# A change to a kernel

A Trainium2 kernel in raw Bass. Each change is traced through the code before it is run; then its result is given, and at the end why.

## The inputs

From the reference program:

~~~python
kernel_name = 'mk_conv_preact_d2_conv_nchw256_r2_c597e8'
~~~

The reference program's inputs, by name, type and shape:

~~~text
x: float32 [4, 128, 112, 112]
L0_conv_ln_gamma: float32 [128]
L0_conv_ln_beta: float32 [128]
L0_conv_w_qkv: float32 [384, 128]
L0_conv_b_qkv: float32 [384]
L0_conv_w_out: float32 [128, 128]
L0_conv_b_out: float32 [128]
L1_conv_Wqkv: float32 [128, 384]
L1_conv_bqkv: float32 [384]
L1_conv_dw_w: float32 [128, 1, 3, 3]
L1_conv_dw_b: float32 [128]
L1_conv_Wproj: float32 [128, 128]
L1_conv_bproj: float32 [128]
L1_conv_bn1_g: float32 [128]
L1_conv_bn1_b: float32 [128]
L1_conv_bn1_m: float32 [128]
L1_conv_bn1_v: float32 [128]
L1_conv_alpha1: float32 [1]
L1_conv_Wfc1: float32 [128, 1024]
L1_conv_bfc1: float32 [1024]
L1_conv_Wfc2: float32 [1024, 128]
L1_conv_bfc2: float32 [128]
L1_conv_bn2_g: float32 [128]
L1_conv_bn2_b: float32 [128]
L1_conv_bn2_m: float32 [128]
L1_conv_bn2_v: float32 [128]
L1_conv_alpha2: float32 [1]
~~~

## The kernel

This version passes the check below. Parts that the changes do not touch are left out, as marked.

~~~python
from contextlib import ExitStack
import numpy as np
import concourse.bass as bass
# ... lines 4 to 9 stand in the diff
P = 128
NIMG, C, H, W = 4, 128, 112, 112
HW = H * W
WIN, NH, HD = 8, 8, 16
STRIP_ROWS = WIN
STRIPS = H // STRIP_ROWS
STRIP = STRIP_ROWS * W
GROUP_PAIRS = (4, 3)
GROUP_FIRST = (0, 4)
GROUPS = 2 * STRIPS
QUADS = 4
VCOLS = 2 * (HD + 1)
BLOCK_ROWS = 4
BLOCK = BLOCK_ROWS * W
# ... lines 24 to 30 stand in the diff
GN_EPS, LN_EPS, BN_EPS = 1e-5, 1e-5, 1e-5
VEC = ["gamma", "beta", "bq", "bk", "bout", "dwb", "bproj", "g1", "b1", "m1", "v1", "a1", "bfc2",
       "g2", "b2", "m2", "v2", "a2", "mask_lo", "mask_hi", "bv", "blq"]
NVEC = len(VEC)
WMATS = ["wq", "wk", "wv", "wout", "lwq", "lwk", "lwv", "wproj"]
CMATS = ["ident", "gmat", "cmask", "bias_lk", "bias_lv"]
def build(nc, x_d, vec_d, fc1b_d, dw_d, wm_d, cm_d, w1_d, w2_d, sel_d, out_d):
    with ExitStack() as ctx:
        def sb(name, shape, dt=F32, stack=ctx):
            return stack.enter_context(nc.sbuf_tensor(name, shape, dt))
        def sem(name):
            return ctx.enter_context(nc.semaphore(name))
        ximg = sb("ximg", [P, HW])
        vec = sb("vec", [P, NVEC])
        fc1b = sb("fc1b", [P, NF])
# ... lines 46 to 55 stand in the diff
        par = sb("par", [P, 16])
        gstats = sb("gstats", [P, GROUPS, 6])
# ... lines 58 to 60 left out
        gcoef = sb("gcoef", [P, 4])
        ctxt = sb("ctxt", [P, P])
# ... lines 63 to 65 left out
        def v(name, n=1):
            k = VEC.index(name)
            return vec[:, k:k + n]
        def wmat(name):
            return wm[:, WMATS.index(name), :]
        def cmat(name):
            return cm[:, CMATS.index(name), :]
        PAR = ["bq_s", "bk_lo", "bk_hi", "s1", "B1", "cb", "s2", "B2", "r1", "r2"]
        def par_(name):
            k = PAR.index(name)
            return par[:, k:k + 1]
# ... lines 77 to 89 left out
        rden = sb("rden", [P, 2, 4, 8], F32, stack_b)
        oh = sb("oh", [P, 2, 512], F32, stack_b)
# ... lines 92 to 113 stand in the diff
        par_sq = sem("par_sq")
        par_chain = sem("par_chain")
        par_ready = sem("par_ready")
        cb_mm = sem("cb_mm")
        gst_ready = sem("gst_ready")
# ... lines 119 to 152 left out
        ot_ready = sem("ot_ready")
        out_mm = sem("out_mm")
# ... lines 155 to 176 stand in the diff
        y_ready = sem("y_ready")
        y_stored = [sem(f"y_stored{n}") for n in range(2)]
        NCONST = 8
        def windows(s, gg):
            w0, n = 2 * GROUP_FIRST[gg], 2 * GROUP_PAIRS[gg]
            a = ximg[:, bass.ds(s * STRIP, STRIP)]
# ... lines 183 to 186 left out
        def group_loop(eng, i, step, prologue, epilogue):
            prologue(i * GROUPS)
            def strip(s, g0):
                for gg in range(2):
                    def near(k, g=g0 + gg if g0 is not None else None):
                        return g is None or 0 <= g + k < GROUPS
                    step(i * GROUPS + s * 2 + gg, s, gg, near)
            strip(0, 0)
            with eng.Fori(1, STRIPS - 1) as s:
                strip(s, None)
# ... lines 197 to 238 stand in the diff
            for bb in range(2):
                sp.wait_ge(y_stored[bb], 16 * NIMG * STRIPS)
        @block.gpsimd
        def _(pool):
            g = nc.gpsimd
            g.memset(neghalf[:], -0.5).then_inc(ones_set, 1)
# ... lines 245 to 251 stand in the diff
            def gn_coef(n):
                pool.wait_ge(gvar_ready, n + 1)
                hold(pool)
                g.tensor_tensor(gcoef[:, 0:1], gdev[:, 1:2], neghalf[:, 0:1], ALU.pow).then_inc(grs_ready, 1)
                pool.wait_ge(grs_ready, n + 1)
                hold(pool)
# ... lines 258 to 270 left out
            def residual(G, s, gg):
# ... lines 272 to 274 left out
                g.tensor_tensor(xw, xw, by_window(ob[:, gg, :], gg), ALU.add).then_inc(x1_ready, 1)
            def step(G, s, gg, near):
                if near(-2):
                    residual(G - 2, s - 1, gg)
                if near(2):
                    ln_rstd(G + 2, gg)
            def epilogue(G0):
                for gg in range(2):
                    residual(G0 + GROUPS - 2 + gg, STRIPS - 1, gg)
# ... lines 284 to 300 stand in the diff
                act.wait_ge(xnt_mm, G + 1)
                a.activation(xn[:, gg, 0:n], bank[5][:, 0:n], ACT.Identity, bias=v("beta"),
                             scale=v("gamma")).then_inc(xn_ready, 1)
            def qk_evac(G, gg):
                n = P * GROUP_PAIRS[gg]
                act.wait_ge(q_mm, G + 1)
                for j in range(QUADS):
                    r = slice(32 * j, 32 * j + 32)
                    m = a.activation(qbd[r, gg, 0:n // 64, j, :],
                                     bank[4][r, 0:n].rearrange("p (w q) -> p w q", q=64), ACT.Identity,
                                     bias=par_("bq_s")[r], scale=float(HD) ** -0.5)
# ... lines 312 to 314 left out
                a.activation(kx[:, gg, 0:n // 64, 0, :], kp, ACT.Identity, bias=par_("bk_lo"),
                             scale=v("mask_lo"))
                a.activation(kx[:, gg, 0:n // 64, 1, :], kp, ACT.Identity, bias=par_("bk_hi"),
                             scale=v("mask_hi")).then_inc(k_ready, 1)
# ... lines 319 to 325 left out
            def ot_evac(G, gg):
                n = P * GROUP_PAIRS[gg]
                act.wait_ge(ot_mm, G + 1)
                a.activation(ot[:, gg, 0:n], bank[4][:, 0:n], ACT.Identity, bias=v("bv")).then_inc(ot_ready, 1)
# ... lines 330 to 338 left out
            def step(G, s, gg, near):
                if near(-2):
                    act.wait_ge(lnrs_ready, G + 1)
                    ob_evac(G - 2, gg)
                if near(1):
                    qk_evac(G + 1, 1 - gg)
                exps(G, gg)
                if near(2):
                    xn_evac(G + 2, gg)
                if near(-1):
                    ot_evac(G - 1, 1 - gg)
            def epilogue(G0):
                act.wait_ge(x1_ready, G0 + GROUPS - 2)
                ob_evac(G0 + GROUPS - 2, 0)
                ot_evac(G0 + GROUPS - 1, 1)
# ... lines 354 to 397 stand in the diff
            d.tensor_tensor(par_("bk_lo"), v("bk"), v("mask_lo"), ALU.mult)
# ... lines 399 to 405 stand in the diff
                    d.memset(vx[64 * s:64 * s + 64, b, :, :, c:c + 1], 1.0)
            dve.wait_ge(par_chain, 2)
            d.tensor_tensor(par_("r1"), par_("r1"), v("g1"), ALU.mult)
            d.tensor_tensor(par_("r2"), par_("r2"), v("g2"), ALU.mult).then_inc(par_chain, 1)
            dve.wait_ge(par_chain, 3)
            d.tensor_tensor(par_("B1"), v("m1"), par_("r1"), ALU.mult)
            d.tensor_tensor(par_("B2"), v("m2"), par_("r2"), ALU.mult)
            d.tensor_tensor(par_("s1"), par_("r1"), v("a1"), ALU.add)
            d.tensor_tensor(par_("s2"), par_("r2"), v("a2"), ALU.add).then_inc(par_chain, 1)
            dve.wait_ge(par_chain, 4)
            d.tensor_tensor(par_("B1"), v("b1"), par_("B1"), ALU.subtract)
# ... lines 417 to 422 stand in the diff
                hold(dve)
                d.bn_aggr(mv[:], gstats[:]).then_inc(gmv_ready, 1)
# ... lines 425 to 427 left out
                d.tensor_tensor(gdev[:, 0:1], mv[:, 0:1], gmv[:, 0:1], ALU.subtract).then_inc(gdev1, 1)
                dve.wait_ge(gdev1, n * 2 + 2)
                d.tensor_tensor(gdev[:, 0:1], gdev[:, 0:1], gdev[:, 0:1], ALU.mult).then_inc(gdev_ready, 1)
                dve.wait_ge(gvar_mm, n + 1)
                d.scalar_tensor_tensor(gdev[:, 1:2], bank[7][:, 2:3], GN_EPS, gmv[:, 1:2], ALU.add,
                                       ALU.add).then_inc(gvar_ready, 1)
            def gn_apply(G, s, gg):
                d.tensor_scalar(by_window(xg[:, gg, :], gg), windows(s, gg), gcoef[:, 0:1],
                                gcoef[:, 1:2], ALU.mult, ALU.add).then_inc(xg_ready, 1)
# ... lines 437 to 454 left out
            def v_evac(G, gg):
                n = GROUP_PAIRS[gg]
                dve.wait_ge(v_mm, G + 1)
                for w2 in range(2):
                    for s in range(2):
                        src = bank[4][64 * w2:64 * w2 + 64, 0:P * n]\
                            .rearrange("p (t j s d) -> p t j s d", j=QUADS, s=2, d=HD)[:, :, :, s, :]
                        dst = vx[64 * s:64 * s + 64, gg, w2:2 * n:2, :, (HD + 1) * s:(HD + 1) * s + HD]
# ... lines 463 to 479 left out
            def normalise(G, gg, h):
# ... lines 481 to 483 left out
                d.reciprocal(rden[:, gg, 2 * h:2 * h + k, :], src[:, :, :, HD]).then_inc(rden_ready, 1)
                dve.wait_ge(rden_ready, G * 2 + 1 + h)
                r = rden[:, gg, 2 * h:2 * h + k, :].unsqueeze(3).to_broadcast([P, k, 8, HD])
                dst = oh[:, gg, 2 * P * h:2 * P * h + P * k].rearrange("p (t e c) -> p t e c", e=8, c=HD)
                d.tensor_tensor(dst, src[:, :, :, 0:HD], r, ALU.mult).then_inc(oh_ready, 1)
# ... lines 489 to 497 left out
            def strip_stats(s, G):
                dve.wait_ge(x1_ready, G)
                for h in range(2):
                    src = ximg[:, bass.ds(s * STRIP + h * BLOCK, BLOCK)]
                    m = d.bn_stats(gstats[:, bass.ds(s * 2 + h, 1), :].rearrange("p a c -> p (a c)"), src)
                return m
            def step(G, s, gg, near):
                if near(2):
                    gn_apply(G + 2, s + 1, gg)
                maxima(G, gg)
                if near(-1):
                    normalise(G - 1, 1 - gg, 0)
                mt_evac(G, gg)
                if near(-1):
                    normalise(G - 1, 1 - gg, 1)
                if near(2):
                    ln_stats(G + 2, gg)
                if near(1):
                    cast_qk(G + 1, 1 - gg)
                if near(2):
                    ln_norm(G + 2, gg)
                if near(1):
                    v_evac(G + 1, 1 - gg)
                if gg == 1 and near(-2):
                    strip_stats(s - 1, G - 1)
            def epilogue(G0):
# ... lines 524 to 536 stand in the diff
                group_loop(dve, i, step, prologue, epilogue)
# ... lines 538 to 603 stand in the diff
                mm(bank[7][:, 0:2], cmat("gmat"), mv[:], start=True, stop=True).then_inc(gmean_mm, 1)
                pe.wait_ge(gdev_ready, n + 1)
                mm(bank[7][:, 2:3], cmat("gmat"), gdev[:, 0:1], start=True, stop=True).then_inc(gvar_mm, 1)
            def ln_transpose(G, gg):
                pe.wait_ge(xg_ready, G + 1)
                for t in range(GROUP_PAIRS[gg]):
                    m = tr(bank[5][:, P * t:P * t + P], xg[:, gg, P * t:P * t + P], cmat("ident"))
# ... lines 611 to 616 left out
            def project_q(G, gg):
                n = P * GROUP_PAIRS[gg]
                pe.wait_ge(xn_ready, G + 1)
                mm(bank[4][:, 0:n], wmat("wq"), xn[:, gg, 0:n], start=True, stop=True).then_inc(q_mm, 1)
            def project_k(G, gg):
                n = P * GROUP_PAIRS[gg]
                mm(bank[5][:, 0:n], wmat("wk"), xn[:, gg, 0:n], start=True, stop=True).then_inc(k_mm, 1)
# ... lines 624 to 663 left out
            def out_project(G, gg):
                n = P * GROUP_PAIRS[gg]
                pe.wait_ge(ot_ready, G + 1)
                mm(bank[5][:, 0:n], wmat("wout"), ot[:, gg, 0:n], start=True, stop=True).then_inc(out_mm, 1)
# ... lines 668 to 676 left out
            def step(G, s, gg, near):
                ng = 1 - gg
                if near(-1):
                    pe.wait_ge(prob_ready, G)
                score_rows(G, gg)
                if near(1):
                    pe.wait_ge(xn_ready, G + 2)
                if near(-2):
                    out_project(G - 2, gg)
                if near(1):
                    if not near(-2):
                        pe.wait_ge(v_ready, G + 1)
                    project_q(G + 1, ng)
                    if near(-2):
                        pe.wait_ge(ob_ready, G - 1)
                    project_k(G + 1, ng)
                if near(-1):
                    pe.wait_ge(prob_ready, G)
                    pe.wait_ge(v_ready, G)
                    if near(-2):
                        pe.wait_ge(oh_ready, G * 2 - 2)
                    attend(G - 1, ng, 0)
                if near(1):
                    pe.wait_ge(q_ready, G + 2)
                else:
                    pe.wait_ge(ot_ready, G - 1)
                transpose_maxima(G, gg)
                if near(-1):
                    attend(G - 1, ng, 1)
                if near(2):
                    pe.wait_ge(k_ready, G + 2)
                    ln_transpose(G + 2, gg)
                pe.wait_ge(mt_ready, G + 1)
                score_cols(G, gg, 0)
                if near(1):
                    project_v(G + 1, ng)
                score_cols(G, gg, 1)
                if near(2):
                    ln_back(G + 2, gg)
                if near(-1):
                    if near(1):
                        pe.wait_ge(v_ready, G + 2)
                    out_transpose(G - 1, ng)
# ... lines 720 to 728 left out
            with pe.Fori(0, NIMG) as i:
                group_norm(i * 2)
# ... lines 731 to 813 stand in the diff
    eye = np.eye(P, dtype=np.float32)
# ... lines 815 to 817 left out
    cmask = (head[:, None] == head[None, :]).astype(np.float32) * np.float32(HD ** -0.5)
# ... lines 819 to 823 left out
def kernel(**inputs):
# ... lines 825 to 827 left out
    eye, gmat, cmask, sel, mask_lo, mask_hi = _constants()
# ... lines 829 to 870 left out
~~~

## The check

Each version is built for the chip and then run in the instruction-level simulator with its race detector on. The run must end, and the outputs must be finite and agree with the reference within bounds. A version can fail by a data race, a semaphore race, a deadlock, NaN or inf, wrong values, a read of memory that it has not written, or a refusal by the build. The simulator fills memory that was never written with NaN and refuses most reads of bytes that still belong to an earlier tile. The race detector takes semaphore waits and drains, with what follows from them, as order. Queue order serves between TensorE's matmuls and transposes, except in the row-tile case below; on another engine it does not order a compute instruction's write after an earlier compute instruction's read, whatever the distance. It also counts as data races, when nothing orders them, two engines on one PSUM bank and 32-partition quadrant, reads included; two matmuls from different row tiles of one tiling mode into one bank and quadrant; and two Pool instructions in which different Q7 cores both read or both write the same 16 partitions, the cores being counted from each operand's start partition. A wait on an engine's compute instruction covers its earlier compute instructions. Most reads of SBUF or PSUM bytes last written under another tensor's name are refused, padding included.

## Change 1, to the kernel above

~~~diff
--- before.py
+++ after.py
@@ -4,6 +4,7 @@
 from concourse import mybir
 F32 = mybir.dt.float32
 BF16 = mybir.dt.bfloat16
+F32R = mybir.dt.float32r
 ALU = mybir.AluOpType
 ACT = mybir.ActivationFunctionType
 AX = mybir.AxisListType
@@ -24,7 +25,12 @@
 BLOCKS = H // BLOCK_ROWS
 CM = 1024
 NF = CM // P
+QUADS_D = BLOCKS // 4
+Q_AT = 3
+FC2_LAG = 4
+CTX_LAG = 2
 QW = W + 2
+RING = 4 * BLOCK_ROWS + 2
 KV_TILES = STRIP // P
 KV_CHUNKS = ((0, 2), (2, 2), (4, 2), (6, 1))
 TAPS = [(dy, dx) for dy in range(3) for dx in range(3)]
@@ -46,10 +52,12 @@
         dw = sb("dw", [P, 9])
         wm = sb("wm", [P, len(WMATS), P])
         cm = sb("cm", [P, len(CMATS), P])
-        w1 = sb("w1", [P, CM])
-        w2 = sb("w2", [P, NF, P])
+        w1s = [sb(f"w1_{n}", [P, CM], F32R) for n in ("hi", "lo")]
+        w2s = [sb(f"w2_{n}", [P, NF, P], F32R) for n in ("hi", "lo")]
+        lws = [sb(f"lw_{n}", [P, 3, P], F32R) for n in ("hi", "lo")]
+        mtaps = [sb(f"mtap_{n}", [P, 9, P], F32R) for n in ("hi", "lo")]
+        qring = [sb(f"qring_{n}", [P, RING, QW], F32R) for n in ("hi", "lo")]
         wp9 = sb("wp9", [P, 9, P])
-        mtap = sb("mtap", [P, 9, P])
         ident16 = sb("ident16", [P, P], BF16)
         sel16 = sb("sel16", [32, 16, P], BF16)
         neghalf = sb("neghalf", [P, 4])
@@ -92,22 +100,35 @@
         ot = sb("ot", [P, 2, 512], F32, stack_b)
         ob = sb("ob", [P, 2, 512], F32, stack_b)
         stack_b.close()
-        stack_c = ctx.enter_context(ExitStack())
-        qimg = sb("qimg", [P, (H + 2) * QW], F32, stack_c)
-        tst = sb("tst", [P, 2, STRIP], F32, stack_c)
-        kv = sb("kv", [P, 2, 2, 2, P], F32, stack_c)
-        krel = sb("krel", [P, 2, 2, P], F32, stack_c)
-        tb = sb("tb", [P, BLOCK], F32, stack_c)
-        zb = sb("zb", [P, BLOCK], F32, stack_c)
-        t1 = sb("t1", [P, 2, BLOCK], F32, stack_c)
-        hb = sb("hb", [P, NF, BLOCK], F32, stack_c)
-        sel_f = hb[0:32, :, :].rearrange("p a b -> p (a b)")[:, 0:16 * P]
-        z2 = sb("z2", [P, BLOCK], F32, stack_c)
-        z3 = sb("z3", [P, BLOCK], F32, stack_c)
-        yb = sb("yb", [P, 2, BLOCK], F32, stack_c)
+        stack_c = ExitStack()
+        tfull = sb("tfull", [P, 2, STRIP], F32, stack_c)
+        tsth = sb("tsth", [P, 2, STRIP], F32R, stack_c)
+        tstl = sb("tstl", [P, 2, STRIP], F32R, stack_c)
+        kv = sb("kv", [P, 4, 2, 2, P], F32, stack_c)
+        krel = sb("krel", [P, 4, 2, P], F32, stack_c)
+        stack_c.close()
+        stack_s = ExitStack()
+        w1f = sb("w1f", [P, CM], F32, stack_s)
+        w2f = sb("w2f", [P, NF, P], F32, stack_s)
+        sel_f = sb("sel_f", [32, 16 * P], F32, stack_s)
+        stack_s.close()
+        tf = sb("tf", [P, 4, BLOCK])
+        tbh = sb("tbh", [P, 2, BLOCK], F32R)
+        tbl = sb("tbl", [P, 2, BLOCK], F32R)
+        qf = sb("qf", [P, BLOCK])
+        zb = sb("zb", [P, BLOCK])
+        t1 = sb("t1", [P, 2, BLOCK])
+        t1h = sb("t1h", [P, BLOCK], F32R)
+        t1l = sb("t1l", [P, BLOCK], F32R)
+        hf = sb("hf", [P, 2, BLOCK])
+        hh = sb("hh", [P, NF, BLOCK], F32R)
+        hl = sb("hl", [P, NF, BLOCK], F32R)
+        z2 = sb("z2", [P, BLOCK])
+        z3 = sb("z3", [P, BLOCK])
+        yb = sb("yb", [P, 2, BLOCK])
         bank = [ctx.enter_context(nc.psum_tensor(f"bank{n}", [P, 512], F32)) for n in range(8)]
         consts_loaded = sem("consts_loaded")
-        x_loaded = sem("x_loaded")
+        x_loaded = [sem(f"x_loaded{n}") for n in range(2)]
         ones_set = sem("ones_set")
         waits_passed = sem("waits_passed")
         consts_cast = sem("consts_cast")
@@ -155,22 +176,34 @@
         ob_ready = sem("ob_ready")
         x1_ready = sem("x1_ready")
         pad_ready = sem("pad_ready")
-        tst_ready = sem("tst_ready")
+        tfull_ready = sem("tfull_ready")
+        tsth_ready = sem("tsth_ready")
+        tstl_ready = sem("tstl_ready")
+        tf_ready = sem("tf_ready")
+        tbh_ready = sem("tbh_ready")
+        tbl_ready = sem("tbl_ready")
         lq_mm = sem("lq_mm")
-        lq_ready = sem("lq_ready")
+        qh_ready = sem("qh_ready")
+        ql_ready = sem("ql_ready")
+        weights_hi = sem("weights_hi")
+        weights_lo = sem("weights_lo")
         kv_mm = sem("kv_mm")
         kv_ready = sem("kv_ready")
         krel_ready = sem("krel_ready")
         ctx_mm = sem("ctx_mm")
         ctxt_ready = sem("ctxt_ready")
         mtap_mm = sem("mtap_mm")
-        mtap_ready = sem("mtap_ready")
-        tb_ready = sem("tb_ready")
+        mtaph_ready = sem("mtaph_ready")
+        mtapl_ready = sem("mtapl_ready")
         conv_mm = sem("conv_mm")
         zb_ready = sem("zb_ready")
         t1_ready = sem("t1_ready")
+        t1h_ready = sem("t1h_ready")
+        t1s_ready = sem("t1s_ready")
         h_mm = sem("h_mm")
-        h_ready = sem("h_ready")
+        hf_ready = sem("hf_ready")
+        hh_ready = sem("hh_ready")
+        hl_ready = sem("hl_ready")
         ff_mm = sem("ff_mm")
         z2_ready = sem("z2_ready")
         t2_ready = sem("t2_ready")
@@ -197,42 +230,55 @@
             strip(STRIPS - 1, GROUPS - 2)
             epilogue(i * GROUPS)
         def block_loop(eng, i, step):
-            def strip(s):
-                for bb in range(2):
-                    step(i * BLOCKS + s * 2 + bb, s, s * 2 + bb, bb,
-                         isinstance(s, int) and s == STRIPS - 1 and bb == 1)
-            strip(0)
-            with eng.Fori(1, STRIPS - 1) as s:
-                strip(s)
-            strip(STRIPS - 1)
+            def four(h, b0):
+                for u in range(4):
+                    def near(k, b=b0 + u if b0 is not None else None):
+                        return b is None or 0 <= b + k < BLOCKS
+                    step(i * BLOCKS + h * 4 + u, h * 2 + u // 2, h * 4 + u, u, near)
+            four(0, 0)
+            with eng.Fori(1, QUADS_D - 1) as h:
+                four(h, None)
+            four(QUADS_D - 1, BLOCKS - 4)
+        def ring_rows(u):
+            return slice(1 + BLOCK_ROWS * u, 1 + BLOCK_ROWS * (u + 1))
+        def ring_copies(u, prev, after):
+            return ([(RING - 1, 0)] if u == 0 and prev else []) + \
+                   ([(0, BLOCK_ROWS - 1)] if u == 3 and after else [])
         def hold(eng):
             eng.sem_inc(waits_passed, 1)
         block = ctx.enter_context(nc.Block())
         @block.sync
         def _(sp):
             for dst, src in ((vec, vec_d), (fc1b, fc1b_d), (dw, dw_d), (wm, wm_d), (cm, cm_d),
-                             (w1, w1_d), (w2, w2_d), (sel_f, sel_d)):
-                sp.dma_start(dst[:] if dst is not sel_f else sel_f, src).then_inc(consts_loaded, 16)
+                             (w1f, w1_d), (w2f, w2_d), (sel_f, sel_d)):
+                sp.dma_start(dst[:], src).then_inc(consts_loaded, 16)
             for s in range(STRIPS):
+                if s >= 2:
+                    sp.wait_ge(x_loaded[s % 2], 16 * (s // 2))
                 sp.dma_start(ximg[:, s * STRIP:(s + 1) * STRIP],
-                             x_d[0, :, s * STRIP:(s + 1) * STRIP]).then_inc(x_loaded, 16)
+                             x_d[0, :, s * STRIP:(s + 1) * STRIP]).then_inc(x_loaded[s % 2], 16)
             def store(i, b, bb, B):
                 sp.wait_ge(y_ready, B + 1)
                 sp.dma_start(out_d[bass.ds(i, 1), :, bass.ds(b * BLOCK, BLOCK)].rearrange("a p n -> p (a n)"),
                              yb[:, bb, :]).then_inc(y_stored[bb], 16)
             with sp.Fori(0, NIMG - 1) as i:
-                def strip(s, last):
+                def strip(h, sp_, last):
+                    s = h * 2 + sp_
                     for bb in range(2):
                         store(i, s * 2 + bb, bb, i * BLOCKS + s * 2 + bb)
+                    sp.wait_ge(x_loaded[sp_], (i * (STRIPS // 2) + (STRIPS // 2) + h) * 16)
+                    hold(sp)
                     if last:
                         for bb in range(2):
                             sp.wait_ge(y_stored[bb], (i + 1) * (16 * STRIPS))
                     sp.dma_start(ximg[:, bass.ds(s * STRIP, STRIP)],
                                  x_d[bass.ds(i + 1, 1), :, bass.ds(s * STRIP, STRIP)]
-                                 .rearrange("a p n -> p (a n)")).then_inc(x_loaded, 16)
-                with sp.Fori(0, STRIPS - 1) as s:
-                    strip(s, False)
-                strip(STRIPS - 1, True)
+                                 .rearrange("a p n -> p (a n)")).then_inc(x_loaded[sp_], 16)
+                with sp.Fori(0, STRIPS // 2 - 1) as h:
+                    strip(h, 0, False)
+                    strip(h, 1, False)
+                strip(STRIPS // 2 - 1, 0, False)
+                strip(STRIPS // 2 - 1, 1, True)
             with sp.Fori(0, STRIPS) as s:
                 for bb in range(2):
                     store(NIMG - 1, s * 2 + bb, bb, (NIMG - 1) * BLOCKS + s * 2 + bb)
@@ -245,7 +291,9 @@
             g.memset(vx[:], 0.0).then_inc(ones_set, 1)
             g.memset(mx[:], 0.0).then_inc(ones_set, 1)
             g.memset(qbd[:], 0.0).then_inc(ones_set, 1)
-            pool.wait_ge(ones_set, 4)
+            for q in qring:
+                g.memset(q[:].bitcast(F32), 0.0).then_inc(ones_set, 1)
+            pool.wait_ge(ones_set, 6)
             pool.wait_ge(par_sq, 2)
             g.tensor_tensor(par_("r1"), par_("s1"), neghalf[:, 0:1], ALU.pow).then_inc(par_chain, 1)
             g.tensor_tensor(par_("r2"), par_("s2"), neghalf[:, 0:1], ALU.pow).then_inc(par_chain, 1)
@@ -284,17 +332,26 @@
             with pool.Fori(0, NIMG) as i:
                 gn_coef(i * 2)
                 group_loop(pool, i, step, prologue, epilogue)
-                pool.wait_ge(x1_ready, (i + 1) * GROUPS)
-                hold(pool)
-                qv = qimg[:].rearrange("p (r c) -> p r c", c=QW)
-                g.memset(qv[:, 0:1, :], 0.0)
-                g.memset(qv[:, H + 1:H + 2, :], 0.0)
-                g.memset(qv[:, 1:H + 1, 0:1], 0.0)
-                g.memset(qv[:, 1:H + 1, QW - 1:QW], 0.0).then_inc(pad_ready, 1)
                 gn_coef(i * 2 + 1)
+                with pool.Fori(0, STRIPS // 2) as h:
+                    for sp in range(2):
+                        pool.wait_ge(tsth_ready, i * STRIPS + h * 2 + sp + 1)
+                        g.tensor_tensor(tstl[:, sp, :], tfull[:, sp, :], tsth[:, sp, :].bitcast(F32),
+                                        ALU.subtract).then_inc(tstl_ready, 1)
+                for row, b in ((RING - 1, BLOCKS - 5), (0, BLOCKS - 4)):
+                    pool.wait_ge(conv_mm, i * BLOCKS + b + 1)
+                    hold(pool)
+                    for q in qring:
+                        m = g.memset(q[:, row, :].bitcast(F32), 0.0)
+                    m.then_inc(pad_ready, 1)
         @block.scalar
         def _(act):
             a = nc.scalar
+            act.wait_ge(consts_loaded, 16 * NCONST)
+            a.activation(w1s[0][:], w1f[:], ACT.Copy)
+            a.activation(w2s[0][:], w2f[:], ACT.Copy)
+            a.activation(lws[0][:], wm[:, WMATS.index("lwq"):WMATS.index("lwq") + 3, :], ACT.Copy)\
+                .then_inc(weights_hi, 1)
             act.wait_ge(par_ready, 1)
             def xn_evac(G, gg):
                 n = P * GROUP_PAIRS[gg]
@@ -354,44 +411,77 @@
                 ob_evac(G0 + GROUPS - 1, 1)
             with act.Fori(0, NIMG) as i:
                 group_loop(act, i, step, prologue, epilogue)
-                act.wait_ge(pad_ready, i + 1)
-                def krel_evac(K, cc, n):
-                    act.wait_ge(kv_ready, K + 1)
-                    a.activation(krel[:, cc % 2, 0:n, :], kv[:, cc % 2, 0:n, 0, :], ACT.Relu)\
-                        .then_inc(krel_ready, 1)
-                def strip_c(s, first):
-                    for bb in range(2):
-                        B = i * BLOCKS + s * 2 + bb
-                        act.wait_ge(lq_mm, B + 1)
-                        rows = qimg[:, bass.ds((s * 2 + bb) * (BLOCK_ROWS * QW) + QW, BLOCK_ROWS * QW)]
-                        a.activation(rows.rearrange("p (r c) -> p r c", c=QW)[:, :, 1:W + 1],
-                                     bank[4 + bb][:, 0:BLOCK].rearrange("p (r c) -> p r c", c=W),
-                                     ACT.Relu, bias=v("blq")).then_inc(lq_ready, 1)
+                def high_strip(s, sp):
+                    act.wait_ge(tfull_ready, i * STRIPS + s + 1)
+                    a.activation(tsth[:, sp, :], tfull[:, sp, :], ACT.Copy).then_inc(tsth_ready, 1)
+                def strip_c(s):
                     for cc, (_, n) in enumerate(KV_CHUNKS):
                         K = (i * STRIPS + s) * len(KV_CHUNKS) + cc
-                        if not (first and cc < 2):
-                            act.wait_ge(ctx_mm, K - 1)
-                        krel_evac(K, cc, n)
-                strip_c(0, True)
-                with act.Fori(1, STRIPS) as s:
-                    strip_c(s, False)
+                        act.wait_ge(kv_ready, K + 1)
+                        a.activation(krel[:, cc, 0:n, :], kv[:, cc, 0:n, 0, :], ACT.Relu)\
+                            .then_inc(krel_ready, 1)
+                high_strip(0, 0)
+                with act.Fori(0, STRIPS // 2 - 1) as h:
+                    high_strip(h * 2 + 1, 1)
+                    strip_c(h * 2)
+                    high_strip(h * 2 + 2, 0)
+                    strip_c(h * 2 + 1)
+                high_strip(STRIPS - 1, 1)
+                strip_c(STRIPS - 2)
+                strip_c(STRIPS - 1)
+                def tb_high(B, u):
+                    act.wait_ge(tf_ready, B + 1)
+                    a.activation(tbh[:, u % 2, :], tf[:, u, :], ACT.Copy).then_inc(tbh_ready, 1)
+                def q_high(B, u, prev=True, after=True):
+                    act.wait_ge(lq_mm, B + 1)
+                    if prev:
+                        act.wait_ge(ql_ready, B)
+                    a.activation(qf[:], bank[5][:, 0:BLOCK], ACT.Relu, bias=v("blq"))
+                    rows = bank[5][:, 0:BLOCK].rearrange("p (r c) -> p r c", c=W)
+                    for ring, row in ring_copies(u, prev, after):
+                        a.activation(qring[0][:, ring, 1:W + 1], rows[:, row, :], ACT.Relu, bias=v("blq"))
+                    a.activation(qring[0][:, ring_rows(u), 1:W + 1], rows, ACT.Relu, bias=v("blq"))\
+                        .then_inc(qh_ready, 1)
+                def hidden(B, j):
+                    H = B * NF + j
+                    act.wait_ge(h_mm, H + 1)
+                    if j >= 2:
+                        act.wait_ge(hl_ready, H - 1)
+                    a.activation(hf[:, j % 2, :], bank[j % 4][:, 0:BLOCK], ACT.Gelu,
+                                 bias=fc1b[:, j:j + 1]).then_inc(hf_ready, 1)
+                    act.wait_ge(hf_ready, H + 1)
+                    a.activation(hh[:, j, :], hf[:, j % 2, :], ACT.Copy).then_inc(hh_ready, 1)
+                def t1_high(B):
+                    act.wait_ge(zb_ready, B + 1)
+                    a.activation(t1h[:], zb[:], ACT.Identity, bias=par_("B1"), scale=par_("s1"))\
+                        .then_inc(t1h_ready, 1)
+                def step_d(B, s, b, u, near):
+                    if near(2):
+                        tb_high(B + 2, (u + 2) % 4)
+                    for j in range(NF):
+                        hidden(B, j)
+                        if j == Q_AT and near(2):
+                            q_high(B + 2, (u + 2) % 4, after=near(3))
+                    if near(1):
+                        t1_high(B + 1)
+                B0 = i * BLOCKS
+                tb_high(B0, 0)
+                tb_high(B0 + 1, 1)
+                q_high(B0, 0, prev=False)
                 act.wait_ge(mtap_mm, i + 1)
                 for t in range(3):
-                    m = a.activation(mtap[:, 3 * t:3 * t + 3, :],
+                    m = a.activation(mtaps[0][:, 3 * t:3 * t + 3, :],
                                      bank[t][:, 0:3 * P].rearrange("p (t o) -> p t o", o=P), ACT.Copy)
-                m.then_inc(mtap_ready, 1)
-                def step_d(B, s, b, bb, last):
-                    for j in range(NF):
-                        act.wait_ge(h_mm, B * NF + j + 1)
-                        a.activation(hb[:, j, :], bank[j % 4][:, 0:BLOCK], ACT.Gelu,
-                                     bias=fc1b[:, j:j + 1]).then_inc(h_ready, 1)
+                m.then_inc(mtaph_ready, 1)
+                q_high(B0 + 1, 1)
+                t1_high(B0)
                 block_loop(act, i, step_d)
         @block.vector
         def _(dve):
             d = nc.vector
             dve.wait_ge(consts_loaded, 16 * NCONST)
             d.tensor_copy(ident16[:], cmat("ident"))
-            d.tensor_copy(sel16[:].rearrange("p a b -> p (a b)"), sel_f).then_inc(consts_cast, 1)
+            d.tensor_copy(sel16[:].rearrange("p a b -> p (a b)"), sel_f[:]).then_inc(consts_cast, 1)
             for t in range(9):
                 d.tensor_scalar(wp9[:, t, :], wmat("wproj"), dw[:, t:t + 1], None, ALU.mult)
             d.tensor_scalar(par_("bq_s"), v("bq"), float(HD) ** -0.5, None, ALU.mult)
@@ -399,7 +489,7 @@
             d.tensor_tensor(par_("bk_hi"), v("bk"), v("mask_hi"), ALU.mult)
             d.tensor_scalar(par_("s1"), v("v1"), BN_EPS, None, ALU.add).then_inc(par_sq, 1)
             d.tensor_scalar(par_("s2"), v("v2"), BN_EPS, None, ALU.add).then_inc(par_sq, 1)
-            dve.wait_ge(ones_set, 4)
+            dve.wait_ge(ones_set, 6)
             for s in range(2):
                 c = (HD + 1) * s + HD
                 for b in range(2):
@@ -417,6 +507,11 @@
             d.tensor_tensor(par_("B2"), v("b2"), par_("B2"), ALU.subtract)
             dve.wait_ge(cb_mm, 1)
             d.tensor_tensor(par_("cb"), bank[7][:, 0:1], v("bproj"), ALU.add).then_inc(par_ready, 1)
+            dve.wait_ge(weights_hi, 1)
+            d.tensor_tensor(w1s[1][:], w1f[:], w1s[0][:].bitcast(F32), ALU.subtract)
+            d.tensor_tensor(w2s[1][:], w2f[:], w2s[0][:].bitcast(F32), ALU.subtract)
+            d.tensor_tensor(lws[1][:], wm[:, WMATS.index("lwq"):WMATS.index("lwq") + 3, :],
+                            lws[0][:].bitcast(F32), ALU.subtract).then_inc(weights_lo, 1)
             dve.wait_ge(par_ready, 1)
             def group_norm(n):
                 dve.wait_ge(gst_ready, n + 1)
@@ -524,13 +619,16 @@
                 normalise(G0 + GROUPS - 1, 1, 0)
                 normalise(G0 + GROUPS - 1, 1, 1)
                 strip_stats(STRIPS - 1, G0 + GROUPS).then_inc(gst_ready, 1)
-            with dve.Fori(0, NIMG) as i:
-                dve.wait_ge(x_loaded, (i + 1) * (16 * STRIPS))
-                hold(dve)
-                with dve.Fori(0, GROUPS) as h:
-                    d.bn_stats(gstats[:, bass.ds(h, 1), :].rearrange("p a c -> p (a c)"),
-                               ximg[:, bass.ds(h * BLOCK, BLOCK)])
-                d.engine_nop().then_inc(gst_ready, 1)
+            def loaded_stats(s):
+                for h in range(2):
+                    src = ximg[:, bass.ds(s * STRIP + h * BLOCK, BLOCK)]
+                    m = d.bn_stats(gstats[:, bass.ds(s * 2 + h, 1), :].rearrange("p a c -> p (a c)"), src)
+                return m
+            for s in range(STRIPS):
+                dve.wait_ge(x_loaded[s % 2], 16 * (s // 2 + 1))
+                m = loaded_stats(s)
+            m.then_inc(gst_ready, 1)
+            def image(i, next_image):
                 group_norm(i * 2)
                 dve.wait_ge(gcoef_ready, i * 2 + 1)
                 hold(dve)
@@ -538,66 +636,120 @@
                 group_norm(i * 2 + 1)
                 dve.wait_ge(gcoef_ready, i * 2 + 2)
                 hold(dve)
-                def norm_strip(s, sp):
-                    d.tensor_scalar(tst[:, sp, :], ximg[:, bass.ds(s * STRIP, STRIP)], gcoef[:, 0:1],
-                                    gcoef[:, 1:2], ALU.mult, ALU.add).then_inc(tst_ready, 1)
-                def strip_c(s, first):
+                def norm_strip(s, sp, reuse=True):
+                    if reuse:
+                        dve.wait_ge(tstl_ready, i * STRIPS + s - 1)
+                    d.tensor_scalar(tfull[:, sp, :], ximg[:, bass.ds(s * STRIP, STRIP)], gcoef[:, 0:1],
+                                    gcoef[:, 1:2], ALU.mult, ALU.add).then_inc(tfull_ready, 1)
+                def strip_c(s):
                     for cc, (_, n) in enumerate(KV_CHUNKS):
-                        K = (i * STRIPS + s) * len(KV_CHUNKS) + cc
-                        dve.wait_ge(kv_mm, K + 1)
-                        if not (first and cc < 2):
-                            dve.wait_ge(ctx_mm, K - 1)
-                        src = bank[2 + cc % 2][:, 0:2 * P * n].rearrange("p (t c) -> p t c", c=2 * P)
+                        dve.wait_ge(kv_mm, (i * STRIPS + s) * len(KV_CHUNKS) + cc + 1)
+                        src = bank[2 + cc][:, 0:2 * P * n].rearrange("p (t c) -> p t c", c=2 * P)
                         bias = cm[:, CMATS.index("bias_lk"):CMATS.index("bias_lk") + 2, :]\
                             .rearrange("p (a b) c -> p a (b c)", a=1).to_broadcast([P, n, 2 * P])
-                        d.tensor_tensor(kv[:, cc % 2, 0:n].rearrange("p t b c -> p t (b c)"), src, bias,
+                        d.tensor_tensor(kv[:, cc, 0:n].rearrange("p t b c -> p t (b c)"), src, bias,
                                         ALU.add).then_inc(kv_ready, 1)
-                norm_strip(0, 0)
-                norm_strip(1, 1)
-                strip_c(0, True)
-                norm_strip(2, 0)
-                strip_c(1, False)
-                with dve.Fori(1, STRIPS // 2 - 1) as h:
+                norm_strip(0, 0, False)
+                norm_strip(1, 1, False)
+                with dve.Fori(0, STRIPS // 2 - 1) as h:
                     for sp in range(2):
-                        norm_strip(h * 2 + sp + 1, 1 - sp)
-                        strip_c(h * 2 + sp, False)
-                norm_strip(STRIPS - 1, 1)
-                strip_c(STRIPS - 2, False)
-                strip_c(STRIPS - 1, False)
-                dve.wait_ge(ctx_mm, (i + 1) * (STRIPS * len(KV_CHUNKS)))
-                d.tensor_tensor(ctxt[:], bank[6][:, 0:P], cmat("cmask"), ALU.mult).then_inc(ctxt_ready, 1)
-                def mix(B, b, bb):
-                    d.tensor_scalar(tb[:], ximg[:, bass.ds(b * BLOCK, BLOCK)], gcoef[:, 0:1],
-                                    gcoef[:, 1:2], ALU.mult, ALU.add).then_inc(tb_ready, 1)
-                    dve.wait_ge(tb_ready, B + 1)
+                        strip_c(h * 2 + sp)
+                        norm_strip(h * 2 + sp + 2, sp)
+                strip_c(STRIPS - 2)
+                strip_c(STRIPS - 1)
+                def norm_block(B, b, u):
+                    d.tensor_scalar(tf[:, u, :], ximg[:, bass.ds(b * BLOCK, BLOCK)], gcoef[:, 0:1],
+                                    gcoef[:, 1:2], ALU.mult, ALU.add).then_inc(tf_ready, 1)
+                def tb_low(B, u):
+                    dve.wait_ge(tbh_ready, B + 1)
+                    d.tensor_tensor(tbl[:, u % 2, :], tf[:, u, :], tbh[:, u % 2, :].bitcast(F32),
+                                    ALU.subtract).then_inc(tbl_ready, 1)
+                def q_low(B, u, prev=True, after=True):
+                    dve.wait_ge(qh_ready, B + 1)
+                    rows = qf[:].rearrange("p (r c) -> p r c", c=W)
+                    for ring, row in ring_copies(u, prev, after):
+                        d.tensor_tensor(qring[1][:, ring, 1:W + 1], rows[:, row, :],
+                                        qring[0][:, ring, 1:W + 1].bitcast(F32), ALU.subtract)
+                    d.tensor_tensor(qring[1][:, ring_rows(u), 1:W + 1], rows,
+                                    qring[0][:, ring_rows(u), 1:W + 1].bitcast(F32), ALU.subtract)\
+                        .then_inc(ql_ready, 1)
+                def h_low(B, j):
+                    dve.wait_ge(hh_ready, B * NF + j + 1)
+                    d.tensor_tensor(hl[:, j, :], hf[:, j % 2, :], hh[:, j, :].bitcast(F32),
+                                    ALU.subtract).then_inc(hl_ready, 1)
+                def mix(B, u):
                     dve.wait_ge(conv_mm, B + 1)
-                    d.scalar_tensor_tensor(zb[:], bank[4 + bb][:, 0:BLOCK], par_("cb"), tb[:], ALU.add,
+                    d.scalar_tensor_tensor(zb[:], bank[4][:, 0:BLOCK], par_("cb"), tf[:, u, :], ALU.add,
                                            ALU.add).then_inc(zb_ready, 1)
                     dve.wait_ge(zb_ready, B + 1)
-                    d.tensor_scalar(t1[:, bb, :], zb[:], par_("s1"), par_("B1"), ALU.mult, ALU.add)\
+                    d.tensor_scalar(t1[:, u % 2, :], zb[:], par_("s1"), par_("B1"), ALU.mult, ALU.add)\
                         .then_inc(t1_ready, 1)
-                def step_d(B, s, b, bb, last):
-                    if not last:
-                        mix(B + 1, b + 1, 1 - bb)
+                    dve.wait_ge(t1_ready, B + 1)
+                    dve.wait_ge(t1h_ready, B + 1)
+                    d.tensor_tensor(t1l[:], t1[:, u % 2, :], t1h[:].bitcast(F32), ALU.subtract)\
+                        .then_inc(t1s_ready, 1)
+                def finish(B, s, b, bb, near):
                     dve.wait_ge(ff_mm, B + 1)
                     d.scalar_tensor_tensor(z2[:], bank[6 + bb][:, 0:BLOCK], v("bfc2"), t1[:, bb, :],
                                            ALU.add, ALU.add).then_inc(z2_ready, 1)
                     dve.wait_ge(z2_ready, B + 1)
                     d.tensor_scalar(z3[:], z2[:], par_("s2"), par_("B2"), ALU.mult, ALU.add)\
                         .then_inc(t2_ready, 1)
-                    if not (isinstance(b, int) and b < 2):
+                    if near(-2):
                         dve.wait_ge(y_stored[bb], (i * STRIPS + s) * 16)
                     dve.wait_ge(t2_ready, B + 1)
                     d.tensor_tensor(yb[:, bb, :], z3[:], ximg[:, bass.ds(b * BLOCK, BLOCK)],
                                     ALU.add).then_inc(y_ready, 1)
-                mix(i * BLOCKS, 0, 0)
+                def next_stats(s, sp):
+                    dve.wait_ge(x_loaded[sp], (i + 1) * (16 * STRIPS // 2) + s * 8 + (16 - 8 * sp))
+                    hold(dve)
+                    return loaded_stats(s)
+                def step_d(B, s, b, u, near):
+                    if near(2):
+                        tb_low(B + 2, (u + 2) % 4)
+                    for j in range(NF):
+                        h_low(B, j)
+                        if j == Q_AT + 1 and near(2):
+                            q_low(B + 2, (u + 2) % 4, after=near(3))
+                    if near(3):
+                        norm_block(B + 3, b + 3, (u + 3) % 4)
+                    if next_image and u % 2 == 1 and near(-4):
+                        next_stats(s - 2, u // 2)
+                    if near(1):
+                        mix(B + 1, (u + 1) % 4)
+                    finish(B, s, b, u % 2, near)
+                B0 = i * BLOCKS
+                dve.wait_ge(tstl_ready, (i + 1) * STRIPS)
+                for b in range(2):
+                    norm_block(B0 + b, b, b)
+                tb_low(B0, 0)
+                dve.wait_ge(ctx_mm, (i + 1) * (STRIPS * len(KV_CHUNKS)))
+                d.tensor_tensor(ctxt[:], bank[6][:, 0:P], cmat("cmask"), ALU.mult).then_inc(ctxt_ready, 1)
+                tb_low(B0 + 1, 1)
+                norm_block(B0 + 2, 2, 2)
+                q_low(B0, 0, prev=False)
+                dve.wait_ge(mtaph_ready, i + 1)
+                for t in range(3):
+                    m = d.tensor_tensor(mtaps[1][:, 3 * t:3 * t + 3, :],
+                                        bank[t][:, 0:3 * P].rearrange("p (t o) -> p t o", o=P),
+                                        mtaps[0][:, 3 * t:3 * t + 3, :].bitcast(F32), ALU.subtract)
+                m.then_inc(mtapl_ready, 1)
+                q_low(B0 + 1, 1)
+                mix(B0, 0)
                 block_loop(dve, i, step_d)
+                if next_image:
+                    next_stats(STRIPS - 2, 0)
+                    next_stats(STRIPS - 1, 1).then_inc(gst_ready, 1)
+            with dve.Fori(0, NIMG - 1) as i:
+                image(i, True)
+            image(NIMG - 1, False)
         @block.tensor
         def _(pe):
             mm = nc.tensor.matmul
             tr = nc.tensor.transpose
             pe.wait_ge(consts_loaded, 16 * NCONST)
             pe.wait_ge(consts_cast, 1)
+            pe.wait_ge(weights_lo, 1)
             mm(bank[7][:, 0:1], wmat("wproj"), v("dwb"), start=True, stop=True).then_inc(cb_mm, 1)
             def group_norm(n):
                 pe.wait_ge(gmv_ready, n + 1)
@@ -731,83 +883,99 @@
                 group_loop(pe, i, step, prologue, epilogue)
                 group_norm(i * 2 + 1)
                 pe.wait_ge(ob_ready, (i + 1) * GROUPS)
-                def lq(s, sp, bb):
-                    B = i * BLOCKS + s * 2 + bb
-                    mm(bank[4 + bb][:, 0:BLOCK], wmat("lwq"), tst[:, sp, bb * BLOCK:(bb + 1) * BLOCK],
-                       start=True, stop=True).then_inc(lq_mm, 1)
-                def lkv(sp, cc):
+                def lkv(s, sp, cc):
                     t0, n = KV_CHUNKS[cc]
                     for t in range(n):
-                        m = mm(bank[2 + cc % 2][:, 2 * P * t:2 * P * t + 2 * P],
-                               tst[:, sp, P * (t0 + t):P * (t0 + t) + P],
-                               wm[:, WMATS.index("lwk"):WMATS.index("lwk") + 2, :].rearrange("p a b -> p (a b)"),
-                               start=True, stop=True)
+                        c = slice(P * (t0 + t), P * (t0 + t) + P)
+                        for k, (x, w) in enumerate(((tsth, lws[0]), (tsth, lws[1]), (tstl, lws[0]))):
+                            if cc == 0 and t == 0 and k == 2:
+                                pe.wait_ge(tstl_ready, i * STRIPS + s + 1)
+                            m = mm(bank[2 + cc][:, 2 * P * t:2 * P * t + 2 * P], x[:, sp, c],
+                                   w[:, 1:3, :].rearrange("p a b -> p (a b)"), start=(k == 0), stop=(k == 2))
                     m.then_inc(kv_mm, 1)
                 def context(K, cc, first=False, last=False):
                     n = KV_CHUNKS[cc][1]
                     pe.wait_ge(krel_ready, K + 1)
                     for t in range(n):
-                        m = mm(bank[6][:, 0:P], kv[:, cc % 2, t, 1, :], krel[:, cc % 2, t, :],
+                        m = mm(bank[6][:, 0:P], kv[:, cc, t, 1, :], krel[:, cc, t, :],
                                start=(first and t == 0), stop=(last and t == n - 1), skip_group_check=True)
                     m.then_inc(ctx_mm, 1)
+                NK = len(KV_CHUNKS)
                 def strip_c(s, sp, first):
-                    K0 = (i * STRIPS + s) * len(KV_CHUNKS)
-                    pe.wait_ge(tst_ready, i * STRIPS + s + 1)
-                    for bb in range(2):
-                        if not first:
-                            pe.wait_ge(lq_ready, i * BLOCKS + s * 2 + bb - 1)
-                        lq(s, sp, bb)
-                    for cc in range(len(KV_CHUNKS)):
-                        if cc >= 2:
-                            pe.wait_ge(kv_ready, K0 + cc - 1)
-                        elif not first:
-                            pe.wait_ge(kv_ready, K0 + cc - 1)
-                        lkv(sp, cc)
-                        if cc > 0:
-                            context(K0 + cc - 1, cc - 1, first=(first and cc == 1))
-                        elif not first:
-                            context(K0 - 1, len(KV_CHUNKS) - 1)
+                    pe.wait_ge(tsth_ready, i * STRIPS + s + 1)
+                    for cc in range(NK):
+                        lkv(s, sp, cc)
+                        if cc >= CTX_LAG or not first:
+                            context((i * STRIPS + s) * NK + cc - CTX_LAG, (cc - CTX_LAG) % NK,
+                                    first=(first and cc == CTX_LAG))
                 strip_c(0, 0, True)
                 strip_c(1, 1, False)
                 with pe.Fori(1, STRIPS // 2) as h:
                     for sp in range(2):
                         strip_c(h * 2 + sp, sp, False)
-                context((i + 1) * (STRIPS * len(KV_CHUNKS)) - 1, len(KV_CHUNKS) - 1, last=True)
+                for cc in range(NK - CTX_LAG, NK):
+                    context((i + 1) * (STRIPS * NK) - NK + cc, cc, last=(cc == NK - 1))
+                def split_mm(out, w, x, start=True, stop=True):
+                    mm(out, w[0], x[0], start=start, stop=False)
+                    mm(out, w[1], x[0], start=False, stop=False)
+                    return mm(out, w[0], x[1], start=False, stop=stop)
+                def lq(B, u):
+                    pe.wait_ge(tbh_ready, B + 1)
+                    pe.wait_ge(tbl_ready, B + 1)
+                    split_mm(bank[5][:, 0:BLOCK], [w[:, 0, :] for w in lws],
+                             [tbh[:, u % 2, :], tbl[:, u % 2, :]]).then_inc(lq_mm, 1)
+                def conv(B, u, near):
+                    pe.wait_ge(ql_ready, B + 2 if near(1) else B + 1)
+                    if not near(1):
+                        pe.wait_ge(pad_ready, (i + 1) * 2)
+                    for t, (dy, dx) in enumerate(TAPS):
+                        src = [q[:, BLOCK_ROWS * u + dy:BLOCK_ROWS * (u + 1) + dy, dx:dx + W] for q in qring]
+                        m = split_mm(bank[4][:, 0:BLOCK], [mt[:, t, :] for mt in mtaps], src,
+                                     start=(t == 0), stop=(t == 8))
+                    m.then_inc(conv_mm, 1)
+                def fc1(B, j):
+                    if j >= 4:
+                        pe.wait_ge(hf_ready, B * NF + j - 3)
+                    out = bank[j % 4][:, 0:BLOCK]
+                    w = [x[:, P * j:P * j + P] for x in w1s]
+                    if j == 0:
+                        pe.wait_ge(t1h_ready, B + 1)
+                    mm(out, w[0], t1h[:], start=True, stop=False)
+                    mm(out, w[1], t1h[:], start=False, stop=False)
+                    if j == 0:
+                        pe.wait_ge(t1s_ready, B + 1)
+                    mm(out, w[0], t1l[:], start=False, stop=True).then_inc(h_mm, 1)
+                def fc2(B, u, j):
+                    out = bank[6 + u % 2][:, 0:BLOCK]
+                    pe.wait_ge(hh_ready, B * NF + j + 1)
+                    mm(out, w2s[0][:, j, :], hh[:, j, :], start=(j == 0), stop=False)
+                    mm(out, w2s[1][:, j, :], hh[:, j, :], start=False, stop=False)
+                    pe.wait_ge(hl_ready, B * NF + j + 1)
+                    m = mm(out, w2s[0][:, j, :], hl[:, j, :], start=False, stop=(j == NF - 1))
+                    if j == NF - 1:
+                        m.then_inc(ff_mm, 1)
+                def step_d(B, s, b, u, near):
+                    for j in range(NF):
+                        fc1(B, j)
+                        if j >= FC2_LAG:
+                            fc2(B, u, j - FC2_LAG)
+                        if j == Q_AT and near(2):
+                            lq(B + 2, (u + 2) % 4)
+                    if near(1):
+                        conv(B + 1, (u + 1) % 4, lambda k: near(k + 1))
+                    for j in range(NF - FC2_LAG, NF):
+                        fc2(B, u, j)
+                B0 = i * BLOCKS
+                lq(B0, 0)
                 pe.wait_ge(ctxt_ready, i + 1)
                 for t in range(3):
                     m = mm(bank[t][:, 0:3 * P], ctxt[:], wp9[:, 3 * t:3 * t + 3, :].rearrange("p a b -> p (a b)"),
                            start=True, stop=True)
                 m.then_inc(mtap_mm, 1)
-                pe.wait_ge(lq_ready, (i + 1) * BLOCKS)
-                pe.wait_ge(mtap_ready, i + 1)
-                def conv(B, b, bb):
-                    for t, (dy, dx) in enumerate(TAPS):
-                        src = qimg[:, bass.ds(b * (BLOCK_ROWS * QW) + dy * QW, BLOCK_ROWS * QW)]\
-                            .rearrange("p (r c) -> p r c", c=QW)[:, :, dx:dx + W]
-                        m = mm(bank[4 + bb][:, 0:BLOCK], mtap[:, t, :], src, start=(t == 0), stop=(t == 8))
-                    m.then_inc(conv_mm, 1)
-                def fc1(B, bb, j):
-                    pe.wait_ge(h_ready, B * NF + j - 3) if j >= 4 else None
-                    mm(bank[j % 4][:, 0:BLOCK], w1[:, P * j:P * j + P], t1[:, bb, :], start=True,
-                       stop=True).then_inc(h_mm, 1)
-                def fc2(B, bb, j):
-                    pe.wait_ge(h_ready, B * NF + j + 1)
-                    m = mm(bank[6 + bb][:, 0:BLOCK], w2[:, j, :], hb[:, j, :], start=(j == 0),
-                           stop=(j == NF - 1))
-                    if j == NF - 1:
-                        m.then_inc(ff_mm, 1)
-                LAG = 3
-                def step_d(B, s, b, bb, last):
-                    pe.wait_ge(t1_ready, B + 1)
-                    for j in range(NF):
-                        fc1(B, bb, j)
-                        if j >= LAG:
-                            fc2(B, bb, j - LAG)
-                    if not last:
-                        conv(B + 1, b + 1, 1 - bb)
-                    for j in range(NF - LAG, NF):
-                        fc2(B, bb, j)
-                conv(i * BLOCKS, 0, 0)
+                pe.wait_ge(qh_ready, B0 + 1)
+                lq(B0 + 1, 1)
+                pe.wait_ge(mtapl_ready, i + 1)
+                conv(B0, 0, lambda k: True)
                 block_loop(pe, i, step_d)
 _HEAD_ORDER = np.concatenate([np.arange(HD) + HD * (j + 4 * s) for j in range(QUADS) for s in range(2)])
 def _constants():
~~~

### Trace

1. The hunks in order.
- Names: `F32R`, `Q_AT`, `FC2_LAG`, `CTX_LAG`, `RING`.
- SBUF: `w1`, `w2` and `mtap` become hi/lo F32R pairs; `lws` and `qring` are new; `qimg` goes. `stack_c` and the new `stack_s` (`w1f`, `w2f`, `sel_f`) are both closed before `tf` to `yb` are placed, so the three overlay.
- Semaphores: `x_loaded` becomes two; `weights_hi`, `weights_lo` and the hi/lo `_ready` set are added.
- `block_loop` goes by fours with `near`; `sp` loads by parity.
- Pool: two ring memsets, `ones_set` 6, `tstl`, halo rows.
- ScalarE: hi halves of the weights at the start, then new C and D phases.
- VectorE: lo halves of the weights after `par_ready`, statistics taken during loading, new C and D.
- TensorE: one added start-up wait, split matmuls, banks 2 to 5 for kv, bank 5 for lq, bank 4 for conv.

2. Overlays in bytes. `tfull` is 2·896·4 = 7168, exactly `tf` (4·448·4). `tsth` sits under `tbh` and `tbl`. Could ScalarE write `tbh` while `lkv` still reads `tsth`? ScalarE has passed `act.wait_ge(kv_ready, K + 1)` for the last K, and `kv_ready` follows `kv_mm`. `tf` waits on `dve.wait_ge(tstl_ready, (i + 1) * STRIPS)`. Both are ordered.

3. Phase C slots. `lkv` of K writes bank 2+cc, last read for K-4. The context issued before it covered K-3 and waited `krel_ready` at K-2, so bank and `kv` slot are free. `high_strip(2h+2)` follows `strip_c(2h)`, so `tsth[0]` has been read by then. `norm_strip(s)` waits for `tstl` of s-2. The slots hold.

4. Loads. Before the reload h of a parity the count is (7i+7+h)·16, which is what `sp` waits for. `next_stats(s, sp)`: s=0 gives 112(i+1)+16; s=1, sp=1 gives 8+8 = 16 over the same base; s=13 gives 104+8 = 112. These are exact, with one load in flight per semaphore. As the Trainium skill says of DMA, only the full 16 means that all data landed, and one semaphore per slot in flight respects that.

5. Ring. RING is 18; block u occupies rows 1+4u to 4+4u, and conv reads rows 4u to 4u+5. u=3 reads row 17, filled by the next u=0 copy; u=0 reads row 0, filled by the u=3 copy. At the image's end pool zeroes row 17 after conv 23 and row 0 after conv 24; `q_high(27)` has `after=near(3)` false, and conv 27 waits `pad_ready` at (i+1)·2. Halo contents are right.

6. Phase D, block b. `q_high(b+2)` follows `lq_mm`, queued after conv(b), so its ring rows are free. `lq(b+2)` overwrites bank 5 only after conv(b) waited for `ql_ready` of b+1. `hf` for j<2 is covered because `fc2(b-1, 7)` waited for its `hl_ready` before `fc1(b, 0)`. Banks 6 and 7: `t1h_ready` of b follows `mix(b)`, which follows `finish(b-2)`. No conflict shows there.

7. Phase D waits between engines. ScalarE's hidden(6) needs hl(4), which VectorE makes before `q_low`; hidden(7) needs hl(5), after it. `q_low` needs `qh_ready`, given after hidden(3). `mix(b+1)` needs conv(b+1), which needs that `q_low`, and `t1_high`, which follows hidden(7). This closes without a cycle.

8. Now the start-up, with the added `pe.wait_ge(weights_lo, 1)`. It stands before TensorE's first matmul:
`mm(bank[7][:, 0:1], wmat("wproj"), v("dwb"), ...).then_inc(cb_mm, 1)`.
Who raises `weights_lo`? Only VectorE's `d.tensor_tensor(lws[1][:], ...).then_inc(weights_lo, 1)`. Where does that stand? The hunk shows the order: `dve.wait_ge(cb_mm, 1)`, then `par_("cb")` with `.then_inc(par_ready, 1)`, then `dve.wait_ge(weights_hi, 1)`, then the three subtractions.

9. Values by hand. DMA brings `consts_loaded` to 128. VectorE casts, and `consts_cast` = 1. Pool's `ones_set` reaches 6; `par_sq` reaches 2; pool and VectorE take `par_chain` through 4. ScalarE writes the hi weights, and `weights_hi` = 1. VectorE computes B1 and B2 and stops at `cb_mm` ≥ 1 with `cb_mm` = 0. TensorE has passed the 128 and `consts_cast` and stops at `weights_lo` ≥ 1 with `weights_lo` = 0.

10. Can anything else free either engine? `cb_mm` is raised by that one matmul, behind TensorE's wait. `weights_lo` is raised by one instruction, behind VectorE's wait. Each engine has a single in-order instruction stream; the Trainium skill says that TensorE's reordering is only LDWEIGHTS pulled ahead of matmuls, and VectorE is strict FIFO. A wait in the sequencer holds what comes after it in the stream, so neither instruction can be issued early. ScalarE then stops at `par_ready`, and pool in `gn_coef` at `gvar_ready`. The cycle is closed on every schedule.

11. Remaining places. `ones_set` 6 matches four old memsets plus two. `lws` takes `lwq` to `lwv`, adjacent in `WMATS`. F32R pairs meet F32R on both sides of each split matmul. `w1f`, `w2f` and `sel_f` are loaded by DMA under their own names before being read. The total space cannot be formed, since lines 77 to 89 are left out.

12. Weighing. Steps 2 to 7 give orders that hold once the kernel runs. Steps 8 to 10 give a hang before the first group norm, independent of timing: TensorE waits for VectorE's `weights_lo`, VectorE for TensorE's `cb_mm`. A build refusal over space or an F32R rule would come earlier, but no printed line shows one. The forecast is a deadlock in start-up.

Verdict before the run: it deadlocks (chance of passing: 3 in 100).

### Result

The version deadlocked.

~~~text
DeadlockException: Deadlock detected!
simulate(): machine quiescent with 13 timeline(s) still parked — deadlock:
  Core 0: DVE waits for PE, PE waits for DVE.
  The program has branches, so an instruction said to be still to come may never run.
  Core 0: DVE is stuck at I-1626 (TensorTensor, kernel.py:509): cb_mm (Sem109) is 0 and must be >= 1. PE I-4098 (Matmult, kernel.py:753) would add 1, but PE is stuck at it.
  Core 0: PE is stuck at I-4098 (Matmult, kernel.py:753): weights_lo (Sem160) is 0 and must be >= 1. DVE I-1630 (TensorTensor, kernel.py:513) would add 1, but comes 3 instructions after I-1626, where DVE is stuck.
  Core 0: SP is stuck at I-6480 (FusedRegOps, just before kernel.py:262): y_ready (Sem181) is 0 and must be >= 1. DVE I-2292 (TensorTensor, kernel.py:701) would add 1, but comes 341 instructions after I-1626, where DVE is stuck; 23 more instructions would add to it.
  Core 0: ACT is stuck at I-468 (RegisterMove, just before kernel.py:359): par_ready (Sem108) is 0 and must be >= 1. DVE I-1626 (TensorTe
~~~

## Trying a fix

Steps 8 to 10 found this: DVE at line 509 lacks `cb_mm` (Sem109), PE at line 753 lacks `weights_lo` (Sem160). A repair has to issue the `cb_mm` matmul before that wait; the wait itself stays, ahead of all split matmuls.

~~~diff
--- before.py
+++ after.py
@@ -750,6 +750,6 @@
             pe.wait_ge(consts_loaded, 16 * NCONST)
             pe.wait_ge(consts_cast, 1)
+            mm(bank[7][:, 0:1], wmat("wproj"), v("dwb"), start=True, stop=True).then_inc(cb_mm, 1)
             pe.wait_ge(weights_lo, 1)
-            mm(bank[7][:, 0:1], wmat("wproj"), v("dwb"), start=True, stop=True).then_inc(cb_mm, 1)
             def group_norm(n):
                 pe.wait_ge(gmv_ready, n + 1)
~~~

The matmul needs only `wm`, `vec` and the two constant waits, so `cb_mm` rises, VectorE passes to the subtractions and `weights_lo` follows. The wait still precedes the first group norm, so the staging reads of `w1f`, `w2f` and `sel_f` end before their bytes are reused. No count changes. The build already got past space; the remaining risk is a race or value fault in phases C or D that the hang hid. Chance of passing: 88 in 100.

The patched version passed the check.

The run confirms the cause, and the forecast's remaining risk of a race or value fault in phases C or D did not appear. The patch cures the cycle: it only moves one matmul ahead of the wait, and the wait stays ahead of the split matmuls, so it gives up no part of the change. The try says that a repair has to issue that matmul before the wait, which is too strict: VectorE's wait for `weights_hi` and its three subtractions could instead stand ahead of `dve.wait_ge(cb_mm, 1)`, since ScalarE raises `weights_hi` after `consts_loaded` alone (not run). Which tensors of `stack_b` lie over the staging bytes is not all printed, so the try's sentence on their reuse rests partly on left-out lines. The patched version was not run on a chip. No run tested a single hunk of change 1 alone.

## Why change 1 failed

The rule comes from the code: a wait must not precede, on its engine, an increment without which the awaited count cannot be reached.

The matmul that raises `cb_mm` stood in the passing kernel too; there TensorE had no `weights_lo` wait before it, so VectorE always got past its own wait.

A chip would hang too (not run). Each engine has its own instruction stream, and the debugging page of the Trainium skill lists unsatisfiable semaphore waits as a cause of hangs.

The trace in hindsight. The trace's forecast was right. Steps 8 to 10 decided it: they placed both waits against both increments.

Step 11 left the SBUF total open because of left-out lines; the first result settles that the build accepted this kernel, since simulation began. Steps 2 to 7 concern phases that the failing run never reached; the patched version, which differs only in the order of one matmul and one wait, passed the check with them in it. No second fault showed.

To carry over. When a change adds a wait before existing work on one engine, follow the awaited increment back through the earlier waits on its own engine, and through the waits that those depend on in turn, and check that none of them needs work now placed behind the new wait.
